# A change to a kernel

A Trainium2 kernel in Tile for eight cores. Each change is traced through the code before it is run; then its result is given, and at the end why.

## The inputs

The reference program's inputs, by name, type and shape, before any split over the cores:

~~~text
L0_attn_hidden_states: bfloat16 [2, 512, 512]
L0_attn_in_proj_w: bfloat16 [18560, 512]
L0_attn_conv_w: bfloat16 [10240, 1, 4]
L0_attn_conv_b: bfloat16 [10240]
L0_attn_dt_bias: bfloat16 [128]
L0_attn_A_log: bfloat16 [128]
L0_attn_D: bfloat16 [128]
L0_attn_norm_weight: bfloat16 [8192]
L0_attn_out_proj_w: bfloat16 [512, 8192]
L0_ffn_W_base: bfloat16 [512, 512]
L0_ffn_b_base: bfloat16 [512]
L0_ffn_W_router: bfloat16 [8, 512]
L0_ffn_A: bfloat16 [8, 16, 512]
L0_ffn_B: bfloat16 [8, 512, 16]
~~~

## The kernel

This version passes the check below. Parts that the changes do not touch are left out, as marked.

~~~python
from concourse import mybir
import concourse.bass as bass
F32 = mybir.dt.float32
BF = mybir.dt.bfloat16
ALU = mybir.AluOpType
ACT = mybir.ActivationFunctionType
AX = mybir.AxisListType
CORES = ("core_a", "core_b", "hbm")
GROUPS = [list(range(8))]
NB, L, D = 2, 512, 512
NT = 8
EPS = 1e-5
PE_PAIRS = (0, 2)
PAYW = 4 * 128 + 3 * 128 + 3 * 128
def input_shard_spec():
    return {
        "L0_attn_out_proj_w": (None, CORES),
        "L0_attn_dt_bias": (CORES,),
        "L0_attn_A_log": (CORES,),
        "L0_attn_D": (CORES,),
        "L0_attn_norm_weight": (CORES,),
    }
def kernel(tc, ins, outs):
    nc = tc.nc
    out = outs[0]
    x_d = ins["L0_attn_hidden_states"]
    w_d = ins["L0_attn_in_proj_w"]
    cw_d = ins["L0_attn_conv_w"]
    cb_d = ins["L0_attn_conv_b"]
    wo_d = ins["L0_attn_out_proj_w"]
    pid = nc.partition_id()
    import contextlib
    with contextlib.ExitStack() as st:
        cst = st.enter_context(tc.tile_pool(name="cst", bufs=1))
# ... lines 35 to 45 stand in the diff
        ewk = early.enter_context(tc.tile_pool(name="ewk", bufs=2))
        xall = ea.tile([128, NT, D], BF, name="xall")
        xt = [xall[:, i, :] for i in range(NT)]
# ... lines 49 to 56 stand in the diff
        wbc = ea.tile([128, 2, D], BF, name="wbc")
# ... lines 58 to 97 stand in the diff
        for u in range(NT):
            c, b = divmod(u, 2)
            q, o = (0, u * 16) if u < 6 else (1, (u - 6) * 16)
            nc.sync.dma_start(out=xres[q][o:o + 16, :], in_=x_d[b, bass.ds(c * 128 + pid * 16, 16), :])
        identf = ea.tile([128, 128], F32, name="identf")
        ident = cst.tile([128, 128], BF, name="ident")
        tri = ea.tile([128, 128], F32, name="tri")
        stri = ea.tile([128, 128], F32, name="stri")
        onesf = ea.tile([128, 128], F32, name="onesf")
        maskb = ea.tile([128, 128], BF, name="maskb")
        ones1 = cst.tile([1, 128], BF, name="ones1")
        onec = cst.tile([128, 1], BF, name="onec")
        mhalf = cst.tile([128, 8], F32, name="mhalf")
        nc.gpsimd.memset(onesf[:], 1.0)
        nc.gpsimd.memset(mhalf[:], -0.5)
        nc.gpsimd.affine_select(out=ident[:], in_=onesf[:], pattern=[[-1, 128]], compare_op=ALU.is_equal, fill=0.0, base=0, channel_multiplier=1)
        nc.gpsimd.affine_select(out=identf[:], in_=onesf[:], pattern=[[-1, 128]], compare_op=ALU.is_equal, fill=0.0, base=0, channel_multiplier=1)
        nc.gpsimd.affine_select(out=tri[:], in_=onesf[:], pattern=[[1, 128]], compare_op=ALU.is_ge, fill=0.0, base=0, channel_multiplier=-1)
        nc.gpsimd.affine_select(out=stri[:], in_=onesf[:], pattern=[[-1, 128]], compare_op=ALU.is_gt, fill=0.0, base=0, channel_multiplier=1)
# ... lines 117 to 119 left out
        DI = {0: 0, 1: 1}
        for p_ in PE_PAIRS:
            for j in range(2):
                DI[2 + 2 * p_ + j] = len(DI)
        dg = cst.tile([128, len(DI), 4, 128], BF, name="dg")
        def diag(t):
            for k in range(4):
                nc.vector.tensor_scalar(out=dg[:, DI[t], k, :], in0=ident[:], scalar1=cw[:, t, k:k + 1], scalar2=None, op0=ALU.mult)
        xnT = [cst.tile([128, 4, 256], BF, name=f"xnT{c}") for c in range(4)]
        mv = cst.tile([128, NT, 2], F32, name="mv")
        rs = cst.tile([128, NT], F32, name="rs")
        ve = cst.tile([128, NT], F32, name="ve")
        def lnorm(c):
            for i in range(2 * c, 2 * c + 2):
                s6 = ewk.tile([128, 6], F32, name="s6")
                nc.vector.bn_stats(out=s6[:], in_=xt[i])
                nc.vector.bn_aggr(out=mv[:, i, :], in_=s6[:])
            ii = slice(2 * c, 2 * c + 2)
# ... lines 138 to 153 stand in the diff
                nc.any.tensor_copy(out=dst[:, :, t0 * 128:(t0 + m) * 128], in_=pt[:])
        wbcT = ea.tile([128, 4, 256], BF, name="wbcT")
        wdtT = ea.tile([128, 4, 16], BF, name="wdtT")
        whT = cst.tile([128, 4, 1024], BF, name="whT")
        wgT = cst.tile([128, 4, 1024], BF, name="wgT")
        woT = cst.tile([128, 8, 512], BF, name="woT")
        gat = [cst.tile([128, 8, 2, 256 if c in (0, 3) else 384], BF, name=f"gat{c}") for c in range(4)]
        pay = [ea.tile([128, 2, 256 if c in (0, 3) else 384], BF, name=f"pay{c}") for c in range(4)]
        CO = 128
        BO = [128, 256, 256]
        hbc = [None]
        def bcpath(c):
            pb = B_((128, 2, 2, 128))
            for t in range(2):
                for k in range(4):
                    nc.tensor.matmul(pb[:, t].rearrange("p b l -> p (b l)"), lhsT=wbcT[:, k, t * 128:(t + 1) * 128], rhs=xnT[c][:, k, :], start=(k == 0), stop=(k == 3))
            hp = ewk.tile([128, 2, 2, 132], BF, name="hpbc")
            if c == 0:
                nc.vector.memset(hp[:, :, :, 0:4], 0.0)
            else:
                nc.gpsimd.tensor_copy(out=hp[:, :, :, 0:4], in_=hbc[0][:, :, :, 128:132])
            nc.vector.tensor_copy(out=hp[:, :, :, 4:132], in_=pb[:])
            hbc[0] = hp
            pcv = B_((128, 2, 2, 128))
            for t in range(2):
                for k in range(4):
                    nc.tensor.matmul(pcv[:, t], lhsT=dg[:, t, k, :], rhs=hp[:, t, :, k + 1:k + 129], start=(k == 0), stop=(k == 3))
            bT = ewk.tile([128, 2, 128], BF, name="bT")
            cT = ewk.tile([128, 2, 128], BF, name="cT")
            nc.scalar.activation(bT[:], pcv[:, 0], ACT.Silu, bias=cbbc[:, 0:1])
            nc.scalar.activation(cT[:], pcv[:, 1], ACT.Silu, bias=cbbc[:, 1:2])
            pg = B_((128, 2, 128))
            for b in range(2):
                nc.tensor.matmul(pg[:, b, :], lhsT=bT[:, b, :], rhs=cT[:, b, :], start=True, stop=True)
            nc.vector.tensor_tensor(out=pay[c][:, :, 0:128], in0=pg[:], in1=maskb[:].unsqueeze(1).to_broadcast([128, 2, 128]), op=ALU.mult)
            if c > 0:
                nc.gpsimd.tensor_copy(out=pay[c][:, :, CO:CO + 128], in_=cT[:])
            if c < 3:
                pt = B_((128, 2, 128), BF)
                for b in range(2):
                    nc.tensor.transpose(pt[:, b, :], bT[:, b, :], ident[:])
                nc.vector.tensor_copy(out=pay[c][:, :, BO[c]:BO[c] + 128], in_=pt[:])
            with tc.collective(replica_groups=GROUPS, shared_outs=[gat[c][:].rearrange("p r b f -> p r (b f)")], sems=1, stream=f"gat{c}") as cc:
# ... lines 197 to 261 stand in the diff
        nc.scalar.activation(dts[:], dtr[:], ACT.Softplus)
        dtc = ea.tile([128, NT, 16], F32, name="dtc")
# ... lines 264 to 271 stand in the diff
        dtAf = dtA[:].rearrange("p c h -> p (c h)")
        pc = B_((128, 3, 128))
# ... lines 274 to 279 stand in the diff
        nc.scalar.activation(ex[:].rearrange("p t c h -> p (t c h)"), pc[:].rearrange("p t m -> p (t m)"), ACT.Exp)
        sdo, dec = ex[:, 0], ex[:, 2]
        wst = cst.tile([128, NT, 16], F32, name="wst")
        nc.vector.tensor_tensor(out=wst[:], in0=ex[:, 1], in1=dts[:], op=ALU.mult)
        vv = ea.tile([128, NT, 16], F32, name="vv")
        nc.vector.tensor_tensor(out=vv[:], in0=lnd[:], in1=acs[:], op=ALU.subtract)
        TL = ea.tile([128, NT, 2, 64], BF, name="TL")
        TR = ea.tile([128, NT, 2, 8, 3], BF, name="TR")
        nc.gpsimd.memset(TL[:], 0.0)
        nc.gpsimd.memset(TL[:, :, :, 0:24], 1.0)
        for (T, src) in ((TL[:, :, :, 24:48].rearrange("p c r (h j) -> p c r h j", j=3), vv), (TR[:], acs)):
            v4 = src[:].rearrange("p c (r h) -> p c r h", r=2)
            r1 = ewk.tile([128, NT, 2, 8], F32, name="r1")
            r2 = ewk.tile([128, NT, 2, 8], F32, name="r2")
            nc.vector.tensor_copy(out=T[:, :, :, :, 0], in_=v4)
            nc.vector.tensor_tensor(out=r1[:], in0=v4, in1=T[:, :, :, :, 0], op=ALU.subtract)
# ... lines 296 to 327 stand in the diff
                nc.tensor.transpose(pt[:, i, r, :], TR[:, i, r].rearrange("p h j -> p (h j)"), ident[:])
# ... lines 329 to 431 stand in the diff
            nc.scalar.mul(part[:], pout[:], rr[:])
            with tc.collective(replica_groups=GROUPS, shared_outs=[recv[q][:, uu, :]], sems=1, stream=f"a2a{i}") as cc:
                inc = cc.remote_dma_broadcast_einops(recv[q][:, uu, :], part[:], remote_sem=cc.sems[0], rearrange="R (S a) d -> S (R a) d", sizes={"a": 16})
# ... lines 435 to 441 stand in the diff
            nc.vector.tensor_tensor(out=x1[:], in0=pr[:], in1=xres[q][:], op=ALU.add)
            s6 = wk.tile([n, 6], F32, name="s6f")
            mv = wk.tile([n, 2], F32, name="mvf")
            nc.vector.bn_stats(out=s6[:], in_=x1[:])
            nc.vector.bn_aggr(out=mv[:], in_=s6[:])
            ve = wk.tile([n, 1], F32, name="vef")
            rs = wk.tile([n, 1], F32, name="rsf")
            nc.gpsimd.tensor_scalar(out=ve[:], in0=mv[:, 1:2], scalar1=EPS, scalar2=None, op0=ALU.add)
# ... lines 450 to 456 stand in the diff
            nc.vector.tensor_copy(out=xn2T[:], in_=pt[:])
            pf = A_((n, 2, 512))
            for k in range(4):
                nc.tensor.matmul(pf[:, 1, 0:136], lhsT=xn2T[:, k, :], rhs=waT[:, k, :], start=(k == 0), stop=(k == 3))
            for k in range(4):
                nc.tensor.matmul(pf[:, 0, :], lhsT=xn2T[:, k, :], rhs=wbT[:, k, :], start=(k == 0), stop=False)
            nc.tensor.matmul(pf[:, 0, :], lhsT=ones1[:, 0:n], rhs=bb[:], start=False, stop=False)
            lg = wk.tile([n, 8], F32, name="lg")
            nc.vector.tensor_copy(out=lg[:], in_=pf[:, 1, 128:136])
            m8 = wk.tile([n, 8], F32, name="m8")
            i8 = wk.tile([n, 8], mybir.dt.uint32, name="i8")
            nc.vector.max(out=m8[:], in_=lg[:])
            nc.vector.max_index(i8[:], m8[:], lg[:])
            i8f = wk.tile([n, 8], F32, name="i8f")
            nc.vector.tensor_copy(out=i8f[:], in_=i8[:])
            dd = wk.tile([n, 2], F32, name="dd")
            nc.vector.tensor_scalar(out=dd[:], in0=m8[:, 0:2], scalar1=m8[:, 0:1], scalar2=None, op0=ALU.subtract)
            ee = wk.tile([n, 2], F32, name="ee")
            es = wk.tile([n, 1], F32, name="es")
            nc.scalar.activation(ee[:], dd[:], ACT.Exp, accum_out=es[:])
            ri = wk.tile([n, 1], F32, name="ri")
            nc.vector.reciprocal(ri[:], es[:])
            pw = wk.tile([n, 2], F32, name="pw")
            nc.vector.tensor_scalar(out=pw[:], in0=ee[:], scalar1=ri[:], scalar2=2.0, op0=ALU.mult, op1=ALU.mult)
            oh0 = wk.tile([n, 8], F32, name="oh0")
            oh1 = wk.tile([n, 8], F32, name="oh1")
            nc.vector.tensor_scalar(out=oh0[:], in0=iota8[0:n, :], scalar1=i8f[:, 0:1], scalar2=pw[:, 0:1], op0=ALU.is_equal, op1=ALU.mult)
            nc.vector.tensor_scalar(out=oh1[:], in0=iota8[0:n, :], scalar1=i8f[:, 1:2], scalar2=pw[:, 1:2], op0=ALU.is_equal, op1=ALU.mult)
            cmb = wk.tile([n, 8], F32, name="cmb")
# ... lines 486 to 492 stand in the diff
            nc.tensor.matmul(pf[:, 0, :], lhsT=hwT[:], rhs=wBT[:], start=False, stop=True)
            oo = wk.tile([n, 512], BF, name="oo", tag="xn2")
            nc.vector.tensor_tensor(out=oo[:], in0=pf[:, 0, :], in1=x1[:], op=ALU.add)
            oall = l1.tile([n, 8, 512], BF, name=f"oall{q}", tag="early")
            with tc.collective(replica_groups=GROUPS, shared_outs=[oall[:]], sems=1, stream=f"out{q}") as cc:
                inc = cc.remote_dma_broadcast_einops(oall[:], oo[:], remote_sem=cc.sems[0], repeat="R p f -> S p R f")
                cc.wait_inc(cc.sems[0], inc, acquire=[oall[:]])
# ... lines 500 to 511 stand in the diff
~~~

## The check

Each version is built for the chip and then run in the instruction-level simulator with its race detector on. The run must end, and the outputs must be finite and agree with the reference within bounds. A version can fail by a data race, a semaphore race, a deadlock, NaN or inf, wrong values, a read of memory that it has not written, or a refusal by the build. The simulator fills memory that was never written with NaN and refuses most reads of bytes that still belong to an earlier tile. Tile gives a tile its slot at its first write; tiles of one tag take their slots in the order in which the code first writes them, while other ready work may be reordered; a deadlock over slots is found when the kernel is built.

## Change 1, to the kernel above

~~~diff
--- before.py
+++ after.py
@@ -35,11 +35,19 @@
         w1 = st.enter_context(tc.tile_pool(name="w1", bufs=1))
         w2 = st.enter_context(tc.tile_pool(name="w2", bufs=2))
         psA = st.enter_context(tc.tile_pool(name="psA", bufs=2, space=bass.MemoryType.PSUM))
-        psB = st.enter_context(tc.tile_pool(name="psB", bufs=4, space=bass.MemoryType.PSUM))
+        psB = st.enter_context(tc.tile_pool(name="psB", bufs=2, space=bass.MemoryType.PSUM))
         def A_(shape=(128, 1024), dt=F32):
             return psA.tile(list(shape), dt, name="pA", tag="pA")
-        def B_(shape=(128, 512), dt=F32):
-            return psB.tile(list(shape), dt, name="pB", tag="pB")
+        psn = [0]
+        def B_(shape=(128, 512), dt=F32, tag=None):
+            if tag is None:
+                tag = "pS" if psn[0] % 2 else "pB"
+                psn[0] += 1
+            return psB.tile(list(shape), dt, name=tag, tag=tag)
+        def G_(shape=(128, 512), dt=F32):
+            return B_(shape, dt, "pB")
+        def S_(shape=(128, 512), dt=F32):
+            return B_(shape, dt, "pS")
         early = contextlib.ExitStack()
         stg = early.enter_context(tc.tile_pool(name="stg", bufs=3))
         ea = early.enter_context(tc.tile_pool(name="ea", bufs=1))
@@ -49,8 +57,8 @@
         def ldx(c):
             for b in range(NB):
                 nc.sync.dma_start(out=xt[c * 2 + b], in_=x_d[b, c * 128:(c + 1) * 128, :])
-        def wraw(src, n=4):
-            t_ = stg.tile([128, n, 4 * D // n], BF, name="wraw", tag="wraw")
+        def wraw(src, n=4, pool=stg, tag="wraw"):
+            t_ = pool.tile([128, n, 4 * D // n], BF, name="wraw", tag=tag)
             nc.sync.dma_start(out=t_[:], in_=src)
             return t_
         ldx(0)
@@ -58,40 +66,39 @@
         wdt = ea.tile([16, D], BF, name="wdt")
         nc.sync.dma_start(out=wbc[:, 0, :], in_=w_d[bass.ds(16384 + pid * 128, 128), :])
         nc.sync.dma_start(out=wbc[:, 1, :], in_=w_d[bass.ds(17408 + pid * 128, 128), :])
-        wh = [wraw(w_d[bass.ds(8192 + pid * 1024, 512), :].rearrange("(t p) d -> p t d", p=128))]
-        ldx(1)
-        nc.sync.dma_start(out=wdt[:], in_=w_d[bass.ds(18432 + pid * 16, 16), :])
-        ldx(2)
-        ldx(3)
-        small = cst.tile([128, 3, 16], BF, name="small")
-        nc.sync.dma_start(out=small[:, 0, :], in_=ins["L0_attn_dt_bias"][:].unsqueeze(0).to_broadcast([128, 16]))
-        nc.sync.dma_start(out=small[:, 1, :], in_=ins["L0_attn_A_log"][:].unsqueeze(0).to_broadcast([128, 16]))
         cw = cst.tile([128, 10, 4], BF, name="cw")
         cbbc = cst.tile([128, 2], BF, name="cbbc")
         cbh = cst.tile([128, 8], BF, name="cbh")
         Dt = cst.tile([128, 8], BF, name="Dt")
+        small = cst.tile([128, 3, 16], BF, name="small")
         cw2 = cw_d.rearrange("c o k -> c (o k)")
         nc.sync.dma_start(out=cw[:, 0, :], in_=cw2[bass.ds(8192 + pid * 128, 128), :])
         nc.sync.dma_start(out=cw[:, 1, :], in_=cw2[bass.ds(9216 + pid * 128, 128), :])
+        ldx(1)
+        ldx(2)
+        ldx(3)
+        nc.sync.dma_start(out=wdt[:], in_=w_d[bass.ds(18432 + pid * 16, 16), :])
         nc.sync.dma_start(out=cbbc[:, 0:1], in_=cb_d[bass.ds(8192 + pid * 128, 128)].unsqueeze(1))
         nc.sync.dma_start(out=cbbc[:, 1:2], in_=cb_d[bass.ds(9216 + pid * 128, 128)].unsqueeze(1))
+        nc.sync.dma_start(out=small[:, 0, :], in_=ins["L0_attn_dt_bias"][:].unsqueeze(0).to_broadcast([128, 16]))
+        nc.sync.dma_start(out=small[:, 1, :], in_=ins["L0_attn_A_log"][:].unsqueeze(0).to_broadcast([128, 16]))
+        wh = [wraw(w_d[bass.ds(8192 + pid * 1024 + q * 512, 512), :].rearrange("(t p) d -> p t d", p=128)) for q in range(2)]
         nc.sync.dma_start(out=cw[:, 2:10, :], in_=cw2[bass.ds(pid * 1024, 1024), :].rearrange("(t p) k -> p t k", p=128))
         nc.sync.dma_start(out=cbh[:], in_=cb_d[bass.ds(pid * 1024, 1024)].rearrange("(t p) -> p t", p=128))
         for hf in range(2):
             nc.sync.dma_start(out=Dt[hf * 64:(hf + 1) * 64, :], in_=ins["L0_attn_D"].rearrange("(t two) -> two t", two=2)[hf].unsqueeze(0).to_broadcast([64, 8]))
-        wh.append(wraw(w_d[bass.ds(8192 + pid * 1024 + 512, 512), :].rearrange("(t p) d -> p t d", p=128)))
         wg = [wraw(w_d[bass.ds(pid * 1024 + q * 512, 512), :].rearrange("(t p) d -> p t d", p=128)) for q in range(2)]
-        wo = [wraw(wo_d[q * 256:(q + 1) * 256, :].rearrange("(t p) c -> p t c", p=128), 2) for q in range(2)]
-        wb = wraw(ins["L0_ffn_W_base"].rearrange("(t p) d -> p t d", p=128))
+        wo = [wraw(wo_d[q * 256:(q + 1) * 256, :].rearrange("(t p) c -> p t c", p=128), 2, cst, f"wo{q}") for q in range(2)]
+        wb = wraw(ins["L0_ffn_W_base"].rearrange("(t p) d -> p t d", p=128), 4, cst, "wbr")
         nw = cst.tile([128, 8], BF, name="nw")
         nc.sync.dma_start(out=nw[:], in_=ins["L0_attn_norm_weight"][:].rearrange("(t p) -> p t", p=128))
-        wa = ea.tile([128, D], BF, name="wa")
+        wa = cst.tile([128, D], BF, name="wa")
         nc.sync.dma_start(out=wa[:], in_=ins["L0_ffn_A"].rearrange("e r d -> (e r) d"))
-        wr = ea.tile([8, D], BF, name="wr")
+        wr = cst.tile([8, D], BF, name="wr")
         nc.sync.dma_start(out=wr[:], in_=ins["L0_ffn_W_router"][:, :])
         bb = cst.tile([1, D], BF, name="bb")
         nc.sync.dma_start(out=bb[:], in_=ins["L0_ffn_b_base"][:].unsqueeze(0))
-        wB = ea.tile([128, 4, 8, 16], BF, name="wB")
+        wB = cst.tile([128, 4, 8, 16], BF, name="wB")
         for e in range(8):
             nc.sync.dma_start(out=wB[:, :, e, :], in_=ins["L0_ffn_B"][e].rearrange("(t p) r -> p t r", p=128))
         xres = [cst.tile([96, D], BF, name="xresA"), cst.tile([32, D], BF, name="xresB")]
@@ -138,16 +145,16 @@
             nc.vector.tensor_scalar(out=ve[:, ii], in0=mv[:, ii, 1], scalar1=EPS, scalar2=None, op0=ALU.add)
             nc.gpsimd.tensor_tensor(out=rs[:, ii], in0=ve[:, ii], in1=mhalf[:, 0:2], op=ALU.pow)
             for i in range(2 * c, 2 * c + 2):
-                xn = ewk.tile([128, D], BF, name="xn")
+                xn = ewk.tile([128, D], BF, name="xn", bufs=3)
                 nc.vector.tensor_scalar(out=xn[:], in0=xt[i], scalar1=mv[:, i, 0:1], scalar2=rs[:, i:i + 1], op0=ALU.subtract, op1=ALU.mult)
                 pt = B_((128, 4, 128), BF)
                 for k in range(4):
                     nc.tensor.transpose(pt[:, k, :], xn[:, k * 128:(k + 1) * 128], ident[:])
                 nc.scalar.copy(xnT[c][:, :, (i % 2) * 128:(i % 2 + 1) * 128], pt[:])
-        def wtrans(dst, src, n, pairs=2):
+        def wtrans(dst, src, n, pairs=2, ps=None):
             for t0 in range(0, n, pairs):
                 m = min(pairs, n - t0)
-                pt = B_((128, 4, m * 128), BF)
+                pt = (ps or B_)((128, 4, m * 128), BF)
                 for j in range(m):
                     for k in range(4):
                         nc.tensor.transpose(pt[:, k, j * 128:(j + 1) * 128], src[:, t0 + j, k * 128:(k + 1) * 128], ident[:])
@@ -197,65 +204,92 @@
                 inc = cc.remote_dma_broadcast_einops(gat[c][:].rearrange("p r b f -> p r (b f)"), pay[c][:].rearrange("p b f -> p (b f)"), remote_sem=cc.sems[0], repeat="R p f -> S p R f")
                 cc.wait_inc(cc.sems[0], inc, acquire=[gat[c][:].rearrange("p r b f -> p r (b f)")])
         hph = [None] * 4
-        hsT, sgT = [None] * 4, [None] * 4
-        def hspath(c):
-            hsT[c] = w2.tile([128, 8, 2, 128], BF, name="hsT")
-            for p_ in range(4):
-                t0 = 2 * p_
-                ph = B_((128, 2, 2, 128))
+        hsT, sgT, hpc = [None] * 4, [None] * 4, {}
+        def hs_in(c, p_):
+            if p_ == 0:
+                hsT[c] = w2.tile([128, 8, 2, 128], BF, name="hsT")
+            t0 = 2 * p_
+            ph = G_((128, 2, 2, 128))
+            for j in range(2):
+                for k in range(4):
+                    nc.tensor.matmul(ph[:, j].rearrange("p b l -> p (b l)"), lhsT=whT[:, k, (t0 + j) * 128:(t0 + j + 1) * 128], rhs=xnT[c][:, k, :], start=(k == 0), stop=(k == 3))
+            hp = w2.tile([128, 2, 2, 132], BF, name=f"hp{p_}")
+            if c == 0:
+                nc.gpsimd.memset(hp[:, :, :, 0:4], 0.0)
+            else:
+                nc.gpsimd.tensor_copy(out=hp[:, :, :, 0:4], in_=hph[p_][:, :, :, 128:132])
+            nc.scalar.copy(hp[:, :, :, 4:132], ph[:])
+            hph[p_] = hp
+        def hs_conv(c, p_):
+            t0 = 2 * p_
+            hp = hph[p_]
+            if p_ in PE_PAIRS:
+                pv = G_((128, 2, 2, 128))
                 for j in range(2):
+                    t = t0 + j
                     for k in range(4):
-                        nc.tensor.matmul(ph[:, j].rearrange("p b l -> p (b l)"), lhsT=whT[:, k, (t0 + j) * 128:(t0 + j + 1) * 128], rhs=xnT[c][:, k, :], start=(k == 0), stop=(k == 3))
-                hp = w2.tile([128, 2, 2, 132], BF, name=f"hp{p_}")
-                if c == 0:
-                    nc.gpsimd.memset(hp[:, :, :, 0:4], 0.0)
-                else:
-                    nc.gpsimd.tensor_copy(out=hp[:, :, :, 0:4], in_=hph[p_][:, :, :, 128:132])
-                nc.scalar.copy(hp[:, :, :, 4:132], ph[:])
-                hph[p_] = hp
-                if p_ in PE_PAIRS:
-                    pv = B_((128, 2, 2, 128))
-                    for j in range(2):
-                        t = t0 + j
-                        if c == 0:
-                            diag(2 + t)
-                        for k in range(4):
-                            nc.tensor.matmul(pv[:, j], lhsT=dg[:, DI[2 + t], k, :], rhs=hp[:, j, :, k + 1:k + 129], start=(k == 0), stop=(k == 3))
-                        nc.scalar.activation(hsT[c][:, t], pv[:, j], ACT.Silu, bias=cbh[:, t:t + 1])
-                else:
-                    acc = w2.tile([128, 2, 2, 128], F32, name="acc")
-                    for j in range(2):
-                        t = t0 + j
-                        nc.vector.tensor_scalar(out=acc[:, j], in0=hp[:, j, :, 4:132], scalar1=cw[:, 2 + t, 3:4], scalar2=cbh[:, t:t + 1], op0=ALU.mult, op1=ALU.add)
-                        for k in range(3):
-                            nc.vector.scalar_tensor_tensor(out=acc[:, j], in0=hp[:, j, :, k + 1:k + 129], scalar=cw[:, 2 + t, k:k + 1], in1=acc[:, j], op0=ALU.mult, op1=ALU.add)
-                    nc.scalar.activation(hsT[c][:, t0:t0 + 2], acc[:], ACT.Silu)
-        def gpath(c):
-            sgT[c] = w2.tile([128, 8, 2, 128], BF, name="sgT")
-            for t0 in range(0, 8, 2):
-                pgt = B_((128, 2, 2, 128))
+                        nc.tensor.matmul(pv[:, j], lhsT=dg[:, DI[2 + t], k, :], rhs=hp[:, j, :, k + 1:k + 129], start=(k == 0), stop=(k == 3))
+                    nc.scalar.activation(hsT[c][:, t], pv[:, j], ACT.Silu, bias=cbh[:, t:t + 1])
+            else:
+                acc = w2.tile([128, 2, 2, 128], F32, name="acc")
                 for j in range(2):
-                    for k in range(4):
-                        nc.tensor.matmul(pgt[:, j].rearrange("p b l -> p (b l)"), lhsT=wgT[:, k, (t0 + j) * 128:(t0 + j + 1) * 128], rhs=xnT[c][:, k, :], start=(k == 0), stop=(k == 3))
-                nc.scalar.activation(sgT[c][:, t0:t0 + 2], pgt[:], ACT.Silu)
+                    t = t0 + j
+                    nc.vector.tensor_scalar(out=acc[:, j], in0=hp[:, j, :, 4:132], scalar1=cw[:, 2 + t, 3:4], scalar2=cbh[:, t:t + 1], op0=ALU.mult, op1=ALU.add)
+                    for k in range(3):
+                        nc.vector.scalar_tensor_tensor(out=acc[:, j], in0=hp[:, j, :, k + 1:k + 129], scalar=cw[:, 2 + t, k:k + 1], in1=acc[:, j], op0=ALU.mult, op1=ALU.add)
+                nc.scalar.activation(hsT[c][:, t0:t0 + 2], acc[:], ACT.Silu)
+        def g_in(c, t0):
+            if t0 == 0:
+                sgT[c] = w2.tile([128, 8, 2, 128], BF, name="sgT")
+            pgt = G_((128, 2, 2, 128))
+            for j in range(2):
+                for k in range(4):
+                    nc.tensor.matmul(pgt[:, j].rearrange("p b l -> p (b l)"), lhsT=wgT[:, k, (t0 + j) * 128:(t0 + j + 1) * 128], rhs=xnT[c][:, k, :], start=(k == 0), stop=(k == 3))
+            nc.scalar.activation(sgT[c][:, t0:t0 + 2], pgt[:], ACT.Silu)
+        LT = cst.tile([128, NT, 2, 2, 128], BF, name="LT")
+        RB = [cst.tile([128, 2, 8, 128], BF, name=f"rb{n}") for n in range(2)]
+        mks = []
+        for k in range(2):
+            mk = ea.tile([128, 128], BF, name=f"mk{k}")
+            nc.gpsimd.affine_select(out=mk[:], in_=onesf[:], pattern=[[1, 128]], compare_op=ALU.is_gt, fill=0.0, base=64 - 64 * k, channel_multiplier=-1)
+            mks.append(mk)
+        dl0 = ea.tile([128, 8], F32, name="dl0")
+        delta = ea.tile([128, 8], BF, name="delta")
+        nc.gpsimd.affine_select(out=dl0[:], in_=onesf[:, 0:8], pattern=[[-3, 8]], compare_op=ALU.is_ge, fill=0.0, base=-24, channel_multiplier=1)
+        nc.gpsimd.affine_select(out=delta[:], in_=dl0[:], pattern=[[3, 8]], compare_op=ALU.is_ge, fill=0.0, base=26, channel_multiplier=-1)
+        negi = ea.tile([128, 64], BF, name="negi")
+        nc.gpsimd.affine_select(out=negi[:], in_=onesf[:, 0:64], pattern=[[-1, 64]], compare_op=ALU.is_equal, fill=0.0, base=-64, channel_multiplier=1)
+        nc.gpsimd.tensor_scalar(out=negi[64:128, :], in0=negi[64:128, :], scalar1=-1.0e30, scalar2=None, op0=ALU.mult)
+        def seg_consts():
+            for k in range(2):
+                nc.scalar.copy(LT[64:128, :, :, k, :].rearrange("p c r s -> p (c r) s"), mks[k][64:128, :].unsqueeze(1).to_broadcast([64, 2 * NT, 128]))
+            for n in range(2):
+                for r in range(2):
+                    nc.gpsimd.tensor_copy(out=RB[n][0:64, r], in_=delta[0:64, :].unsqueeze(2).to_broadcast([64, 8, 128]))
+                    nc.gpsimd.tensor_copy(out=RB[n][64:128, r].rearrange("p h (k l) -> p (h k) l", k=2), in_=negi[64:128, :].unsqueeze(1).to_broadcast([64, 16, 64]))
+        expA = ea.tile([128, 16], F32, name="expA")
+        nc.scalar.activation(expA[:], small[:, 1, :], ACT.Exp)
+        lnorm(0)
         diag(0)
         diag(1)
-        lnorm(0)
         wtrans(wbcT, wbc, 2)
         bcpath(0)
-        for q in range(2):
-            wtrans(whT[:, :, q * 512:(q + 1) * 512], wh[q], 4)
         for c in range(1, 4):
             lnorm(c)
-        hspath(0)
         pt = B_((128, 4, 16), BF)
         for k in range(4):
             nc.tensor.transpose(pt[:, k, :], wdt[:, k * 128:(k + 1) * 128], ident[0:16, 0:16])
-        nc.any.tensor_copy(out=wdtT[:], in_=pt[:])
+        nc.vector.tensor_copy(out=wdtT[:], in_=pt[:])
         pdt = B_((128, NT, 16))
         for i in range(NT):
             for k in range(4):
                 nc.tensor.matmul(pdt[:, i, :], lhsT=xnT[i // 2][:, k, (i % 2) * 128:(i % 2 + 1) * 128], rhs=wdtT[:, k, :], start=(k == 0), stop=(k == 3))
+        seg_consts()
+        for q in range(2):
+            for t in range(2 + 4 * q, 6 + 4 * q):
+                if t in DI:
+                    diag(t)
+            wtrans(whT[:, :, q * 512:(q + 1) * 512], wh[q], 4)
         dtr = ea.tile([128, NT, 16], F32, name="dtr")
         nc.vector.tensor_tensor(out=dtr[:], in0=pdt[:], in1=small[:, 0, :].unsqueeze(1).to_broadcast([128, NT, 16]), op=ALU.add)
         dts = ea.tile([128, NT, 16], F32, name="dts")
@@ -264,8 +298,6 @@
         nc.vector.tensor_scalar(out=dtc[:], in0=dts[:], scalar1=1e-19, scalar2=None, op0=ALU.max)
         lnd = ea.tile([128, NT, 16], F32, name="lnd")
         nc.scalar.activation(lnd[:], dtc[:], ACT.Ln)
-        expA = ea.tile([128, 16], F32, name="expA")
-        nc.scalar.activation(expA[:], small[:, 1, :], ACT.Exp)
         dtA = ea.tile([128, NT, 16], F32, name="dtA")
         nc.vector.scalar_tensor_tensor(out=dtA[:], in0=dts[:], scalar=-1.0, in1=expA[:].unsqueeze(1).to_broadcast([128, NT, 16]), op0=ALU.mult, op1=ALU.mult)
         nc.vector.tensor_scalar(out=dtA[:], in0=dtA[:], scalar1=-110.0, scalar2=None, op0=ALU.max)
@@ -274,6 +306,8 @@
         nc.tensor.matmul(pc[:, 0, :], lhsT=tri[:], rhs=dtAf, start=True, stop=True)
         nc.tensor.matmul(pc[:, 1, :], lhsT=stri[:], rhs=dtAf, start=True, stop=True)
         nc.tensor.matmul(pc[:, 2, :], lhsT=onesf[:], rhs=dtAf, start=True, stop=True)
+        for p_ in range(4):
+            hs_in(0, p_)
         acs = cst.tile([128, NT, 16], F32, name="acs")
         nc.vector.tensor_copy(out=acs[:].rearrange("p c h -> p (c h)"), in_=pc[:, 0, :])
         ex = cst.tile([128, 3, NT, 16], F32, name="ex")
@@ -296,32 +330,13 @@
             nc.vector.tensor_copy(out=T[:, :, :, :, 1], in_=r1[:])
             nc.vector.tensor_tensor(out=r2[:], in0=r1[:], in1=T[:, :, :, :, 1], op=ALU.subtract)
             nc.vector.tensor_copy(out=T[:, :, :, :, 2], in_=r2[:])
-        LT = cst.tile([128, NT, 2, 2, 128], BF, name="LT")
-        RB = [cst.tile([128, 2, 8, 128], BF, name=f"rb{n}") for n in range(2)]
-        for k in range(2):
-            mk = ewk.tile([128, 128], F32, name="mk")
-            nc.gpsimd.affine_select(out=mk[:], in_=onesf[:], pattern=[[1, 128]], compare_op=ALU.is_gt, fill=0.0, base=64 - 64 * k, channel_multiplier=-1)
-            nc.vector.tensor_copy(out=LT[64:128, :, :, k, :].rearrange("p c r s -> p (c r) s"), in_=mk[64:128, :].unsqueeze(1).to_broadcast([64, 2 * NT, 128]))
-        dl0 = ea.tile([128, 8], F32, name="dl0")
-        dl1 = ea.tile([128, 8], F32, name="dl1")
-        delta = ea.tile([128, 8], BF, name="delta")
-        nc.gpsimd.affine_select(out=dl0[:], in_=onesf[:, 0:8], pattern=[[-3, 8]], compare_op=ALU.is_ge, fill=0.0, base=-24, channel_multiplier=1)
-        nc.gpsimd.affine_select(out=dl1[:], in_=dl0[:], pattern=[[3, 8]], compare_op=ALU.is_ge, fill=0.0, base=26, channel_multiplier=-1)
-        nc.vector.tensor_copy(out=delta[:], in_=dl1[:])
-        negi = ea.tile([128, 64], BF, name="negi")
-        nc.vector.tensor_scalar(out=negi[64:128, :], in0=identf[64:128, 64:128], scalar1=-1.0e30, scalar2=None, op0=ALU.mult)
-        for n in range(2):
-            nc.gpsimd.memset(RB[n][0:64], 0.0)
-            for r in range(2):
-                nc.vector.tensor_copy(out=RB[n][0:48, r], in_=delta[0:48, :].unsqueeze(2).to_broadcast([48, 8, 128]))
-                nc.vector.tensor_copy(out=RB[n][64:128, r].rearrange("p h (k l) -> p (h k) l", k=2), in_=negi[64:128, :].unsqueeze(1).to_broadcast([64, 16, 64]))
         TRt = cst.tile([24, NT, 2, 128], BF, name="TRt")
         pt = A_((64, NT, 2, 128), BF)
         for i in range(NT):
             for r in range(2):
                 nc.tensor.transpose(pt[:, i, r, :], TL[:, i, r, :], ident[:])
-        for k in range(2):
-            nc.vector.tensor_copy(out=LT[0:64, :, :, k, :], in_=pt[:])
+        nc.vector.tensor_copy(out=LT[0:64, :, :, 0, :], in_=pt[:])
+        nc.scalar.copy(LT[0:64, :, :, 1, :], pt[:])
         pt = A_((24, NT, 2, 128), BF)
         for i in range(NT):
             for r in range(2):
@@ -329,103 +344,131 @@
         nc.vector.tensor_copy(out=TRt[:], in_=pt[:])
         for q in range(2):
             wtrans(wgT[:, :, q * 512:(q + 1) * 512], wg[q], 4)
-        gpath(0)
-        for c in range(1, 4):
-            bcpath(c)
+        for p_ in range(4):
+            hs_conv(0, p_)
         dD = cst.tile([128, 8, 128], BF, name="dD")
         for t in range(8):
             nc.vector.tensor_scalar(out=dD[:, t, :], in0=ident[:], scalar1=Dt[:, t:t + 1], scalar2=None, op0=ALU.mult)
-        for t in range(8):
-            pt = B_((128, 512), BF)
+        for t0 in range(0, 8, 2):
+            g_in(0, t0)
+        for c in range(1, 4):
+            bcpath(c)
+        d16f = cst.tile([128, 16], F32, name="d16f")
+        nc.vector.tensor_reduce(out=d16f[:], in_=identf[:].rearrange("p (j h) -> p h j", h=16), axis=AX.X, op=ALU.add)
+        early.close()
+        wk = st.enter_context(tc.tile_pool(name="wk", bufs=2, reuse_waits="tile"))
+        l1 = st.enter_context(tc.tile_pool(name="l1", bufs=1, reuse_waits="tile"))
+        def wo_t(t):
+            pt = G_((128, 512), BF)
             for q in range(4):
                 nc.tensor.transpose(pt[:, q * 128:(q + 1) * 128], wo[q // 2][:, q % 2, t * 128:(t + 1) * 128], ident[:])
             nc.vector.tensor_scalar(out=woT[:, t, :], in0=pt[:], scalar1=nw[:, t:t + 1], scalar2=None, op0=ALU.mult)
-        d16f = cst.tile([128, 16], F32, name="d16f")
-        nc.vector.tensor_reduce(out=d16f[:], in_=identf[:].rearrange("p (j h) -> p h j", h=16), axis=AX.X, op=ALU.add)
         sel = cst.tile([128, 6, 96], BF, name="sel")
-        nc.vector.memset(sel[:], 0.0)
-        for u in range(6):
-            nc.vector.tensor_copy(out=sel[:, u, u * 16:(u + 1) * 16], in_=d16f[:])
         iota8 = cst.tile([128, 8], F32, name="iota8")
-        nc.gpsimd.iota(iota8[:], pattern=[[1, 8]], base=0, channel_multiplier=0, allow_small_or_imprecise_dtypes=True)
         wbT = cst.tile([128, 4, 512], BF, name="wbT")
         waT = cst.tile([128, 4, 136], BF, name="waT")
         wBT = cst.tile([128, 512], BF, name="wBT")
-        wtrans(wbT, wb, 4)
-        pt = B_((128, 4, 136), BF)
-        for k in range(4):
-            nc.tensor.transpose(pt[:, k, 0:128], wa[:, k * 128:(k + 1) * 128], ident[:])
-            nc.tensor.transpose(pt[:, k, 128:136], wr[:, k * 128:(k + 1) * 128], ident[0:8, 0:8])
-        nc.vector.tensor_copy(out=waT[:], in_=pt[:])
-        pt = B_((128, 512), BF)
-        for t in range(4):
-            nc.tensor.transpose(pt[:, t * 128:(t + 1) * 128], wB[:, t].rearrange("p e r -> p (e r)"), ident[:])
-        nc.vector.tensor_copy(out=wBT[:], in_=pt[:])
-        early.close()
-        wk = st.enter_context(tc.tile_pool(name="wk", bufs=2, reuse_waits="tile"))
-        l1 = st.enter_context(tc.tile_pool(name="l1", bufs=1, reuse_waits="tile"))
+        def ffn_w():
+            nc.gpsimd.memset(sel[:], 0.0)
+            for u in range(6):
+                nc.gpsimd.tensor_copy(out=sel[:, u, u * 16:(u + 1) * 16], in_=d16f[:])
+            nc.gpsimd.iota(iota8[:], pattern=[[1, 8]], base=0, channel_multiplier=0, allow_small_or_imprecise_dtypes=True)
+            wtrans(wbT, wb, 4, ps=G_)
+            pt = G_((128, 4, 136), BF)
+            for k in range(4):
+                nc.tensor.transpose(pt[:, k, 0:128], wa[:, k * 128:(k + 1) * 128], ident[:])
+                nc.tensor.transpose(pt[:, k, 128:136], wr[:, k * 128:(k + 1) * 128], ident[0:8, 0:8])
+            nc.vector.tensor_copy(out=waT[:], in_=pt[:])
+            pt = G_((128, 512), BF)
+            for t in range(4):
+                nc.tensor.transpose(pt[:, t * 128:(t + 1) * 128], wB[:, t].rearrange("p e r -> p (e r)"), ident[:])
+            nc.vector.tensor_copy(out=wBT[:], in_=pt[:])
         recv = [l1.tile([128, 6, 512], BF, name="recvA"), l1.tile([128, 2, 512], BF, name="recvB")]
         prev = [None, None]
-        def ssd(c, b):
-            i = c * 2 + b
-            q, uu = (0, i) if i < 6 else (1, i - 6)
+        U = [dict() for _ in range(NT + 1)]
+        def rbload(i):
             rb = RB[i % 2]
             for h in range(8):
                 nc.sync.dma_start(out=rb[3 * h:3 * h + 3, :, h, :], in_=TRt[3 * h:3 * h + 3, i, :, :])
-            M = wk.tile([128, 16, 128], BF, name="M")
-            for r in range(2):
-                pd = A_((128, 2, 512))
-                for k in range(2):
-                    nc.tensor.matmul(pd[:, k, :].rearrange("p (h l) -> p h l", h=8), lhsT=LT[:, i, r, k, :], rhs=rb[:, r, :, k * 64:(k + 1) * 64], start=True, stop=True)
-                Lm = wk.tile([128, 8, 128], BF, name="Lm")
-                nc.scalar.activation(Lm[:].rearrange("p h (k l) -> p k h l", k=2), pd[:].rearrange("p k (h l) -> p k h l", h=8), ACT.Exp)
-                nc.vector.tensor_tensor(out=M[:, r * 8:(r + 1) * 8, :], in0=Lm[:], in1=gat[c][:, :, b, 0:128], op=ALU.mult)
-            pT = B_((128, 8, 128), BF)
+        def seg(i, r):
+            c, b = divmod(i, 2)
+            rb = RB[i % 2]
+            if r == 0:
+                U[i]["M"] = wk.tile([128, 16, 128], BF, name="M")
+            M = U[i]["M"]
+            pd = A_((128, 2, 512))
+            for k in range(2):
+                nc.tensor.matmul(pd[:, k, :].rearrange("p (h l) -> p h l", h=8), lhsT=LT[:, i, r, k, :], rhs=rb[:, r, :, k * 64:(k + 1) * 64], start=True, stop=True)
+            Lm = wk.tile([128, 8, 128], BF, name="Lm")
+            nc.scalar.activation(Lm[:].rearrange("p h (k l) -> p k h l", k=2), pd[:].rearrange("p k (h l) -> p k h l", h=8), ACT.Exp)
+            nc.vector.tensor_tensor(out=M[:, r * 8:(r + 1) * 8, :], in0=Lm[:], in1=gat[c][:, :, b, 0:128], op=ALU.mult)
+        def hstok(i):
+            c, b = divmod(i, 2)
+            pT = S_((128, 8, 128), BF)
             for t in range(8):
                 nc.tensor.transpose(pT[:, t, :], hsT[c][:, t, b, :], ident[:])
             hs = wk.tile([128, 1024], BF, name="hs")
             nc.any.tensor_copy(out=hs[:], in_=pT[:].rearrange("p t c -> p (t c)"))
-            if c > 0:
-                po = A_()
-                for g in range(8):
-                    nc.tensor.matmul(po[:, g * 128:(g + 1) * 128], lhsT=gat[c][:, g, b, CO:CO + 128], rhs=prev[b][:, g * 128:(g + 1) * 128], start=True, stop=True)
-                t1 = wk.tile([128, 1024], BF, name="t1")
-                nc.vector.tensor_tensor(out=t1[:].rearrange("p (r g q) -> p g r q", r=2, g=8), in0=po[:].rearrange("p (g r q) -> p g r q", g=8, r=2), in1=sdo[:, i, :].rearrange("p (r g) -> p g r", r=2).unsqueeze(3).to_broadcast([128, 8, 2, 64]), op=ALU.mult)
+            U[i]["hs"] = hs
+            if c < 3:
+                xw = wk.tile([128, 1024], BF, name="xw")
+                nc.gpsimd.tensor_tensor(out=xw[:].rearrange("p (g r q) -> p g r q", g=8, r=2), in0=hs[:].rearrange("p (r g q) -> p g r q", r=2, g=8), in1=wst[:, i, :].rearrange("p (r g) -> p g r", r=2).unsqueeze(3).to_broadcast([128, 8, 2, 64]), op=ALU.mult)
+                U[i]["xw"] = xw
+        def yoff(i):
+            c, b = divmod(i, 2)
+            if c == 0:
+                return
+            po = A_()
+            for g in range(8):
+                nc.tensor.matmul(po[:, g * 128:(g + 1) * 128], lhsT=gat[c][:, g, b, CO:CO + 128], rhs=prev[b][:, g * 128:(g + 1) * 128], start=True, stop=True)
+            t1 = wk.tile([128, 1024], BF, name="t1")
+            nc.vector.tensor_tensor(out=t1[:].rearrange("p (r g q) -> p g r q", r=2, g=8), in0=po[:].rearrange("p (g r q) -> p g r q", g=8, r=2), in1=sdo[:, i, :].rearrange("p (r g) -> p g r", r=2).unsqueeze(3).to_broadcast([128, 8, 2, 64]), op=ALU.mult)
+            U[i]["t1"] = t1
+        def ydiag(i):
+            c, b = divmod(i, 2)
+            hs, M = U[i]["hs"], U[i]["M"]
             py = A_((128, 8, 128))
             for h in range(16):
                 o = (h % 2) * 64
                 nc.tensor.matmul(py[o:o + 64, h // 2, :], lhsT=hs[:, h * 64:(h + 1) * 64], rhs=M[:, h, :], start=(h % 8 < 2), stop=False, skip_group_check=True)
+            for t in range(8):
+                nc.tensor.matmul(py[:, t, :], lhsT=dD[:, t, :], rhs=hsT[c][:, t, b, :], start=False, stop=(c == 0 and t % 4 == 3), skip_group_check=True)
             if c > 0:
                 for t in range(8):
-                    nc.tensor.matmul(py[:, t, :], lhsT=t1[:, t * 128:(t + 1) * 128], rhs=ident[:], start=False, stop=False, skip_group_check=True)
-            for t in range(8):
-                nc.tensor.matmul(py[:, t, :], lhsT=dD[:, t, :], rhs=hsT[c][:, t, b, :], start=False, stop=(t % 4 == 3), skip_group_check=True)
+                    nc.tensor.matmul(py[:, t, :], lhsT=U[i]["t1"][:, t * 128:(t + 1) * 128], rhs=ident[:], start=False, stop=(t % 4 == 3), skip_group_check=True)
             xg = wk.tile([128, 8, 128], BF, name="xg")
             nc.vector.tensor_tensor(out=xg[:], in0=py[:], in1=sgT[c][:, :, b, :], op=ALU.mult)
-            if c < 3:
-                xw = wk.tile([128, 1024], BF, name="xw")
-                nc.gpsimd.tensor_tensor(out=xw[:].rearrange("p (g r q) -> p g r q", g=8, r=2), in0=hs[:].rearrange("p (r g q) -> p g r q", r=2, g=8), in1=wst[:, i, :].rearrange("p (r g) -> p g r", r=2).unsqueeze(3).to_broadcast([128, 8, 2, 64]), op=ALU.mult)
-                pss = A_()
-                for g in range(8):
-                    nc.tensor.matmul(pss[:, g * 128:(g + 1) * 128], lhsT=gat[c][:, g, b, BO[c]:BO[c] + 128], rhs=xw[:, g * 128:(g + 1) * 128], start=True, stop=True)
-                nprev = wk.tile([128, 1024], BF, name=f"prev{b}")
-                if c == 0:
-                    nc.any.tensor_copy(out=nprev[:], in_=pss[:])
-                else:
-                    tmp = l1.tile([128, 1024], BF, name="tmp")
-                    nc.gpsimd.tensor_tensor(out=tmp[:].rearrange("p (g r q) -> p g r q", g=8, r=2), in0=prev[b][:].rearrange("p (g r q) -> p g r q", g=8, r=2), in1=dec[:, i, :].rearrange("p (r g) -> p g r", r=2).unsqueeze(3).to_broadcast([128, 8, 2, 64]), op=ALU.mult)
-                    nc.vector.tensor_tensor(out=nprev[:], in0=pss[:], in1=tmp[:], op=ALU.add)
-                prev[b] = nprev
-            sq = l1.tile([128, 8, 128], BF, name="sq")
-            nc.gpsimd.tensor_tensor(out=sq[:], in0=xg[:], in1=xg[:], op=ALU.mult)
-            pq = B_((128, 512))
+            U[i]["xg"] = xg
+            sq = wk.tile([128, 8, 128], BF, name="sq")
+            (nc.gpsimd if i < 6 else nc.vector).tensor_tensor(out=sq[:], in0=xg[:], in1=xg[:], op=ALU.mult)
+            U[i]["sq"] = sq
+        def states(i):
+            c, b = divmod(i, 2)
+            if c == 3:
+                return
+            xw = U[i]["xw"]
+            pss = A_()
+            for g in range(8):
+                nc.tensor.matmul(pss[:, g * 128:(g + 1) * 128], lhsT=gat[c][:, g, b, BO[c]:BO[c] + 128], rhs=xw[:, g * 128:(g + 1) * 128], start=True, stop=True)
+            nprev = wk.tile([128, 1024], BF, name=f"prev{b}")
+            if c == 0:
+                nc.any.tensor_copy(out=nprev[:], in_=pss[:])
+            else:
+                tmp = l1.tile([128, 1024], BF, name="tmp")
+                nc.gpsimd.tensor_tensor(out=tmp[:].rearrange("p (g r q) -> p g r q", g=8, r=2), in0=prev[b][:].rearrange("p (g r q) -> p g r q", g=8, r=2), in1=dec[:, i, :].rearrange("p (r g) -> p g r", r=2).unsqueeze(3).to_broadcast([128, 8, 2, 64]), op=ALU.mult)
+                nc.vector.tensor_tensor(out=nprev[:], in0=pss[:], in1=tmp[:], op=ALU.add)
+            prev[b] = nprev
+        def outp(i):
+            q, uu = (0, i) if i < 6 else (1, i - 6)
+            xg, sq = U[i]["xg"], U[i]["sq"]
+            pq = S_((128, 512))
             for t in range(8):
                 nc.tensor.matmul(pq[:, 0:1], lhsT=sq[:, t, :], rhs=onec[:], start=(t == 0), stop=(t == 7))
             vr = wk.tile([128, 1], F32, name="vr")
             nc.vector.tensor_scalar(out=vr[:], in0=pq[:, 0:1], scalar1=1.0 / 1024, scalar2=EPS, op0=ALU.mult, op1=ALU.add)
             rr = wk.tile([128, 1], F32, name="rr")
             nc.gpsimd.tensor_tensor(out=rr[:], in0=vr[:], in1=mhalf[:, 0:1], op=ALU.pow)
-            pout = B_((128, 512))
+            pout = S_((128, 512))
             for t in range(8):
                 nc.tensor.matmul(pout[:], lhsT=xg[:, t, :], rhs=woT[:, t, :], start=(t == 0), stop=(t == 7))
             part = wk.tile([128, 512], BF, name="part")
@@ -435,7 +478,7 @@
                 cc.wait_inc(cc.sems[0], inc, acquire=[recv[q][:, uu, :]])
         def ffn(q, nu):
             n = nu * 16
-            pr = B_((n, 512))
+            pr = S_((n, 512))
             for u in range(nu):
                 nc.tensor.matmul(pr[:], lhsT=sel[:, u, 0:n], rhs=recv[q][:, u, :], start=(u == 0), stop=(u == nu - 1))
             x1 = l1.tile([n, 512], F32, name="x1f")
@@ -450,7 +493,7 @@
             nc.gpsimd.tensor_tensor(out=rs[:], in0=ve[:], in1=mhalf[0:n, 0:1], op=ALU.pow)
             xn2 = wk.tile([n, 512], BF, name="xn2")
             nc.vector.tensor_scalar(out=xn2[:], in0=x1[:], scalar1=mv[:, 0:1], scalar2=rs[:], op0=ALU.subtract, op1=ALU.mult)
-            pt = B_((128, 4, n), BF)
+            pt = S_((128, 4, n), BF)
             for k in range(4):
                 nc.tensor.transpose(pt[:, k, :], xn2[:, k * 128:(k + 1) * 128], ident[0:n, 0:n])
             xn2T = wk.tile([128, 4, n], BF, name="xn2T")
@@ -486,7 +529,7 @@
             nc.vector.tensor_tensor(out=cmb[:], in0=oh0[:], in1=oh1[:], op=ALU.add)
             hw = wk.tile([n, 8, 16], BF, name="hw")
             nc.vector.tensor_tensor(out=hw[:], in0=pf[:, 1, 0:128].rearrange("p (e r) -> p e r", e=8), in1=cmb[:].unsqueeze(2).to_broadcast([n, 8, 16]), op=ALU.mult)
-            pt = B_((128, n), BF)
+            pt = S_((128, n), BF)
             nc.tensor.transpose(pt[:], hw[:].rearrange("p e r -> p (e r)"), ident[0:n, 0:n])
             hwT = wk.tile([128, n], BF, name="hwT")
             nc.vector.tensor_copy(out=hwT[:], in_=pt[:])
@@ -500,12 +543,44 @@
             for u in range(nu):
                 c, b = divmod(u + 6 * q, 2)
                 nc.sync.dma_start(out=out[b, c * 128:(c + 1) * 128, :].rearrange("(r a) d -> a r d", a=16), in_=oall[u * 16:(u + 1) * 16])
-        for c in range(4):
-            if c > 0:
-                hspath(c)
-                gpath(c)
-            ssd(c, 0)
-            ssd(c, 1)
-            if c == 2:
+        def bg(i):
+            c = i // 2 + 1
+            if c > 3:
+                return []
+            if i % 2 == 0:
+                return [lambda: hs_in(c, 0), lambda: hs_in(c, 1), lambda: (hs_conv(c, 0), hs_conv(c, 1)), lambda: hs_in(c, 2), lambda: hs_in(c, 3)]
+            return [lambda: hs_conv(c, 2), lambda: (g_in(c, 0), hs_conv(c, 3)), lambda: g_in(c, 2), lambda: g_in(c, 4), lambda: g_in(c, 6)]
+        rbload(0)
+        rbload(1)
+        hstok(0)
+        seg(0, 0)
+        seg(0, 1)
+        for i in range(NT):
+            todo = bg(i)
+            def step(n=1):
+                for _ in range(n):
+                    if todo:
+                        todo.pop(0)()
+            if i + 2 < NT:
+                rbload(i + 2)
+            yoff(i)
+            step()
+            if i + 1 < NT:
+                seg(i + 1, 0)
+            ydiag(i)
+            if i == 0:
+                for t in range(8):
+                    wo_t(t)
+            if i + 1 < NT:
+                seg(i + 1, 1)
+            states(i)
+            step(2)
+            if i + 1 < NT:
+                hstok(i + 1)
+            if i == 6:
                 ffn(0, 6)
+            step(2)
+            outp(i)
+            if i == 2:
+                ffn_w()
         ffn(1, 2)
~~~

### Trace

1. Hunks in order.
- Pools: psB drops from 4 to 2 buffers but has two tags, pB and pS. `G_` and `S_` pick one, and bare `B_` alternates.
- `wraw` takes a pool and tag. Loads are reordered; `wo` (2 tiles), `wb`, `wa`, `wr`, `wB` move to `cst`.
- `xn` gets bufs=3, and `wtrans` gets `ps`.
- `hspath` and `gpath` split into `hs_in`, `hs_conv`, `g_in`. `LT`, `RB`, `mks`, `delta`, `negi` are built earlier by `seg_consts`.
- `hs_in(0, p_)` is placed between the `pc` matmuls and the `pc` reads; `LT` rows 0:64 are copied by two engines.
- `early.close()` comes before the woT and FFN weight work, which becomes `wo_t` and `ffn_w`.
- `ssd` splits into `rbload`, `seg`, `hstok`, `yoff`, `ydiag`, `states`, `outp`; `sq` moves from `l1` to `wk`.
- `ffn` uses `S_`; a new driver interleaves everything through `bg` and `step`.

2. PSUM banks. pA has 2 slots of up to 4 KiB (`(128, 1024)` F32), so 4 banks. psB has 2 tags times 2 slots of 2 KiB, so 4 banks: `(128, 8, 128)` BF is 2 KiB, `(128, 2, 2, 128)` F32 is 2 KiB. The total is 8, the number the Trainium skill gives. This closes.

3. Does holding `pc` over `hs_in(0, 0..3)` jam tag pB? At most one of the two pB slots holds `pc`. Each `ph` is released by `nc.scalar.copy(hp[:, :, :, 4:132], ph[:])`, which does not need `pc`, and the readers of `pc` do not need `ph`. No cycle results.

4. `stg` has 3 slots and four writers: wh0, wh1, wg0, wg1. wg1 waits for wh0, released by `wtrans(whT...)` for q=0. That transpose needs `ident` and wh0, neither behind wg1 on the sync queue. `cw[:, 2:10, :]` is issued before wg1 too. This closes.

5. Segment constants. `delta` is one where 24+3h <= p <= 26+3h, so rows 0:24 and 48:64 are zero. `RB[n][0:64, r]` writes all 64 rows. `rbload` then overwrites `rb[3 * h:3 * h + 3, :, h, :]`, ordered as a write after write on the tracked tile. `negi` selects p = 64 + j, then rows 64:128 are scaled by -1.0e30, equal to the old `identf[64:128, 64:128]` product. `mk` holds only 0 and 1, so BF loses nothing. GpSimd touches only SBUF in these lines.

6. diag: `if t in DI` for t in 2..5 then 6..9 reaches 2, 3, 6, 7, the keys made from `PE_PAIRS = (0, 2)`. All are written before `hs_conv(0, p_)` reads `dg[:, DI[2 + t], k, :]`. This closes.

7. Driver, first trip: `rbload(0)`, `rbload(1)`, `hstok(0)`, `seg(0, 0)`, `seg(0, 1)`. At i=0, `rbload(2)` rewrites RB[0] after both segs of 0 are traced. `seg(1, 0)` takes the second `M`; `ydiag(0)` releases the first. `wo_t` writes `woT` before `outp(0)`.
Middle trip i=2: `bg(2)` has c=2, five items taken 1+2+2. hsT[2] takes the slot of hsT[0], last read by `ydiag(1)` earlier. `ffn_w()` runs before `ffn(0, 6)` at i=6.
Last trip i=7: no seg or hstok; `outp(7)` precedes `ffn(1, 2)`.
`states(i)` runs after `yoff(i)`, so `yoff(i)` reads the previous chunk's `prev[b]`, as it did.

8. `ydiag` moves the t1 term behind the dD term. The start flags remain on h%8<2, the stop is on the last group for c=0 and c>0, and addition order alone changes. No fault.

9. Does SBUF hold the enlarged `cst` together with `wk` and `l1`? Moving `wo`, `wb`, `wa`, `wr`, `wB` out of the closing pools keeps them resident in the late phase. The sum is formed per partition, with small tiles rounded to 32 bytes.
cst, large tiles: wo0+wo1 8192, wbr 4096, wa, wr, bb, wB 4096, xres 2048, dg 6*4*128*2 = 6144, xnT 8192, whT+wgT+woT 24576, gat 8192+12288+12288+8192 = 40960, acs+ex+wst 2560, LT 8192, RB 8192, TRt 4096, dD 2048, sel 1152, wbT 4096, waT 1088, wBT 1024. Sum 130752.
cst, small tiles (small, cw, cbbc, cbh, Dt, nw, ident, ones1, onec, mhalf, mv, rs, ve, d16f, iota8): 1120. cst = 131872.
w2, two buffers: hsT 4096, sgT 4096, hp0..3 4*1056 = 4224, acc 2048; 14464*2 = 28928.

10. wk, two buffers: M 4096; Lm, hs, xw, t1, xg, sq, prev0, prev1 8*2048 = 16384; part 1024; xn2 (with oo) 1024; xn2T 768; hw 256; hwT 192; eighteen small tiles 576. Sum 24320, times 2 = 48640.
l1: recvA 6144, recvB 2048, tmp 2048, x1f 2048, oall 8192 (both share tag "early"). Sum 20480.
Late total: 131872 + 28928 + 48640 + 20480 = 229920 bytes.

11. Limit: the Trainium skill's SBUF page gives 224 KiB active on trn2, about 208 KiB = 212992 bytes after the DMA scratch. The new total is 16928 bytes over that, and even 544 above the raw 229376.
Cross-check with the passing version: there cst lacks 8192+4096+3072 = 15360, so 116512; wk without sq is 22272*2 = 44544; l1 with sq is 22528; w2 is unchanged. Total 212512, which fits in about 212,800 by about 300 bytes. The sum therefore agrees with the passing code and leaves no room for 17408 bytes of growth.

12. Could early release save it? `early.close()` frees stg, ea and ewk before `wk` and `l1`, and the sum already omits them. `cst` and `w2` stay open under `st`. The moved tiles have own tags ("wo0", "wo1", "wbr", and names), so none shares a slot. Lines 117 to 119 are left out and could only add tiles. For the early phase: stg 12288, ea about 27500, ewk about 9400, giving about 210000 with cst and w2; this is near the limit but the late phase exceeds it regardless.

13. Weighing: PSUM slots, loop order, constants and flags hold in the printed lines. Space does not: the 15360 bytes kept in `cst` and the second `sq` buffer (net 2048) push the late phase to 229920 bytes. Allocation is settled when the kernel is built, before any run, and is independent of schedule. The forecast is a refusal by the build for lack of SBUF space at the `wk`/`l1` pools.

Verdict before the run: the build refuses it (chance of passing: 6 in 100).

### Result

The version was refused by the build.

~~~text
ValueError: Not enough space for pool "l1" with 20 kb per partition, max_allocated=0 in MemoryType.SB. There was 3.3125 kb per partition left
Pool allocated at kernel.py:401
~~~

## Trying a fix

Steps 9 to 12 found it: the message gives "l1" 20 kb with 3.3125 left, 17088 bytes short. Raw weights kept in `cst` take 15360. A repair must free 1728 more; one-slot tags "early" and "tmp" sit idle at the needed times, and `sq` stays double-buffered.

~~~diff
--- before.py
+++ after.py
@@ -89,17 +89,8 @@
             nc.sync.dma_start(out=Dt[hf * 64:(hf + 1) * 64, :], in_=ins["L0_attn_D"].rearrange("(t two) -> two t", two=2)[hf].unsqueeze(0).to_broadcast([64, 8]))
         wg = [wraw(w_d[bass.ds(pid * 1024 + q * 512, 512), :].rearrange("(t p) d -> p t d", p=128)) for q in range(2)]
-        wo = [wraw(wo_d[q * 256:(q + 1) * 256, :].rearrange("(t p) c -> p t c", p=128), 2, cst, f"wo{q}") for q in range(2)]
-        wb = wraw(ins["L0_ffn_W_base"].rearrange("(t p) d -> p t d", p=128), 4, cst, "wbr")
         nw = cst.tile([128, 8], BF, name="nw")
         nc.sync.dma_start(out=nw[:], in_=ins["L0_attn_norm_weight"][:].rearrange("(t p) -> p t", p=128))
-        wa = cst.tile([128, D], BF, name="wa")
-        nc.sync.dma_start(out=wa[:], in_=ins["L0_ffn_A"].rearrange("e r d -> (e r) d"))
-        wr = cst.tile([8, D], BF, name="wr")
-        nc.sync.dma_start(out=wr[:], in_=ins["L0_ffn_W_router"][:, :])
         bb = cst.tile([1, D], BF, name="bb")
         nc.sync.dma_start(out=bb[:], in_=ins["L0_ffn_b_base"][:].unsqueeze(0))
-        wB = cst.tile([128, 4, 8, 16], BF, name="wB")
-        for e in range(8):
-            nc.sync.dma_start(out=wB[:, :, e, :], in_=ins["L0_ffn_B"][e].rearrange("(t p) r -> p t r", p=128))
         xres = [cst.tile([96, D], BF, name="xresA"), cst.tile([32, D], BF, name="xresB")]
         for u in range(NT):
@@ -359,8 +350,20 @@
         wk = st.enter_context(tc.tile_pool(name="wk", bufs=2, reuse_waits="tile"))
         l1 = st.enter_context(tc.tile_pool(name="l1", bufs=1, reuse_waits="tile"))
+        wo = l1.tile([128, 4, 1024], BF, name="woraw", tag="early")
+        for q in range(2):
+            nc.sync.dma_start(out=wo[:, 2 * q:2 * q + 2, :], in_=wo_d[q * 256:(q + 1) * 256, :].rearrange("(t p) c -> p t c", p=128))
+        def ffn_raw():
+            f_ = l1.tile([128, 7, D], BF, name="fraw", tag="early")
+            nc.sync.dma_start(out=f_[:, 0:4, :], in_=ins["L0_ffn_W_base"].rearrange("(t p) d -> p t d", p=128))
+            nc.sync.dma_start(out=f_[:, 4, :], in_=ins["L0_ffn_A"].rearrange("e r d -> (e r) d"))
+            nc.sync.dma_start(out=f_[0:8, 5, :], in_=ins["L0_ffn_W_router"][:, :])
+            wB = f_[:, 6, :].rearrange("p (t e r) -> p t e r", t=4, e=8)
+            for e in range(8):
+                nc.sync.dma_start(out=wB[:, :, e, :], in_=ins["L0_ffn_B"][e].rearrange("(t p) r -> p t r", p=128))
+            return f_
         def wo_t(t):
             pt = G_((128, 512), BF)
             for q in range(4):
-                nc.tensor.transpose(pt[:, q * 128:(q + 1) * 128], wo[q // 2][:, q % 2, t * 128:(t + 1) * 128], ident[:])
+                nc.tensor.transpose(pt[:, q * 128:(q + 1) * 128], wo[:, q, t * 128:(t + 1) * 128], ident[:])
             nc.vector.tensor_scalar(out=woT[:, t, :], in0=pt[:], scalar1=nw[:, t:t + 1], scalar2=None, op0=ALU.mult)
         sel = cst.tile([128, 6, 96], BF, name="sel")
@@ -374,13 +377,13 @@
                 nc.gpsimd.tensor_copy(out=sel[:, u, u * 16:(u + 1) * 16], in_=d16f[:])
             nc.gpsimd.iota(iota8[:], pattern=[[1, 8]], base=0, channel_multiplier=0, allow_small_or_imprecise_dtypes=True)
-            wtrans(wbT, wb, 4, ps=G_)
+            wtrans(wbT, fr, 4, ps=G_)
             pt = G_((128, 4, 136), BF)
             for k in range(4):
-                nc.tensor.transpose(pt[:, k, 0:128], wa[:, k * 128:(k + 1) * 128], ident[:])
-                nc.tensor.transpose(pt[:, k, 128:136], wr[:, k * 128:(k + 1) * 128], ident[0:8, 0:8])
+                nc.tensor.transpose(pt[:, k, 0:128], fr[:, 4, k * 128:(k + 1) * 128], ident[:])
+                nc.tensor.transpose(pt[:, k, 128:136], fr[0:8, 5, k * 128:(k + 1) * 128], ident[0:8, 0:8])
             nc.vector.tensor_copy(out=waT[:], in_=pt[:])
             pt = G_((128, 512), BF)
             for t in range(4):
-                nc.tensor.transpose(pt[:, t * 128:(t + 1) * 128], wB[:, t].rearrange("p e r -> p (e r)"), ident[:])
+                nc.tensor.transpose(pt[:, t * 128:(t + 1) * 128], fr[:, 6, t * 128:(t + 1) * 128], ident[:])
             nc.vector.tensor_copy(out=wBT[:], in_=pt[:])
         recv = [l1.tile([128, 6, 512], BF, name="recvA"), l1.tile([128, 2, 512], BF, name="recvB")]
@@ -455,5 +458,5 @@
                 nc.any.tensor_copy(out=nprev[:], in_=pss[:])
             else:
-                tmp = l1.tile([128, 1024], BF, name="tmp")
+                tmp = l1.tile([128, 1024], BF, name="tmp", tag="tmp")
                 nc.gpsimd.tensor_tensor(out=tmp[:].rearrange("p (g r q) -> p g r q", g=8, r=2), in0=prev[b][:].rearrange("p (g r q) -> p g r q", g=8, r=2), in1=dec[:, i, :].rearrange("p (r g) -> p g r", r=2).unsqueeze(3).to_broadcast([128, 8, 2, 64]), op=ALU.mult)
                 nc.vector.tensor_tensor(out=nprev[:], in0=pss[:], in1=tmp[:], op=ALU.add)
@@ -482,5 +485,5 @@
             for u in range(nu):
                 nc.tensor.matmul(pr[:], lhsT=sel[:, u, 0:n], rhs=recv[q][:, u, :], start=(u == 0), stop=(u == nu - 1))
-            x1 = l1.tile([n, 512], F32, name="x1f")
+            x1 = l1.tile([n, 512], F32, name="x1f", tag="tmp")
             nc.vector.tensor_tensor(out=x1[:], in0=pr[:], in1=xres[q][:], op=ALU.add)
             s6 = wk.tile([n, 6], F32, name="s6f")
@@ -572,4 +575,5 @@
                 for t in range(8):
                     wo_t(t)
+                fr = ffn_raw()
             if i + 1 < NT:
                 seg(i + 1, 1)
~~~

Removing 15360 bytes from `cst` leaves 18752 for `l1`, which now needs 18432: 320 bytes to spare. Slot "early" passes from `wo` to `fraw` after `wo_t`, then to `oall0` and `oall1`; slot "tmp" reaches `x1f` after `states(5)`. Each handover follows the last reads in program order, so no slot cycle is expected. The risks are the thin margin, the later loads and any fault that the build refusal hid. Chance of passing: 77 in 100.

The patched version passed the check.

The patched version passed the check and was not run on a chip. The run confirms that the late pools now fit; it does not measure the forecast's 320 bytes. The patch cures the fault and keeps double-buffered `sq`, but gives up the early loads of `wo` and the FFN weights, which now follow `early.close()`. By the sum, one slot for `sq` would also free 2048, in place of the shared "tmp"; no run tested that.

## Why change 1 failed

`early.close()` runs before `wo_t` and `ffn_w`, and the change gives their sources space in a pool that is open then. The change takes it in `cst`, with tags of their own, where it counts against every pool opened later under `st`. The rule is the message's: a pool must fit in what the open pools leave per partition. Before the change the raw weights went with the early pools and `sq` had one slot, so the same sum fitted.

On a chip. The build refuses this version, so no program exists and nothing reaches a chip.

The trace in hindsight. Steps 9 to 11 decided it, adding the late phase pool by pool; the cause is the real one. The shortage of 16928 is 160 below the message's 17088, a gap that no printed line explains.

Step 1 is false: "`LT`, `RB`, `mks`, `delta`, `negi` are built earlier by `seg_consts`". `seg_consts` fills only `RB` and rows 64:128 of `LT`; `mks`, `delta` and `negi` are built outside it. This did not affect the verdict.

The first result settles that `wk` was placed and `l1` was not. Step 12's early total of about 210000 counts printed lines only. The pass of the patched version shows that the refusal hid no second fault that this check finds in the lines that the patch keeps.

To carry over. When work moves past the close of a staging pool and its sources are moved to a pool that is open then, add those bytes, unless the sources share a slot that is idle then and large enough, and any extra slot that a tile gets by moving to a pool with more buffers, to the late-phase total per partition.
